# A change to a kernel

A Trainium2 kernel in raw Bass. Each change is traced through the code before it is run; then its result is given, and at the end why.

## The inputs

From the reference program:

~~~python
kernel_name = 'mk_flamingo_gated_d1_seqx_r2_573eb0'
~~~

The reference program's inputs, by name, type and shape:

~~~text
x: float32 [16, 512, 1024]
ctx_2048: float32 [16, 512, 1024]
g_xattn: float32 [1]
g_ffn: float32 [1]
L0_xattn_ssm_kernel: float32 [64, 1024]
L0_xattn_D: float32 [64]
L0_ffn_gate_w: float32 [1024, 7]
L0_ffn_expert_bias: float32 [7]
L0_ffn_shared_w1: float32 [1, 1024, 1024]
L0_ffn_shared_w2: float32 [1, 512, 1024]
L0_ffn_routed_w1: float32 [7, 1024, 1024]
L0_ffn_routed_w2: float32 [7, 512, 1024]
~~~

## The kernel

This version passes the check below. Parts that the changes do not touch are left out, as marked.

~~~python
import math
import numpy as np
import concourse.bass as bass
from concourse import mybir
from contextlib import ExitStack
F32 = mybir.dt.float32
F32R = mybir.dt.float32r
I32 = mybir.dt.int32
ALU = mybir.AluOpType
ACT = mybir.ActivationFunctionType
AX = mybir.AxisListType
P = 128
BANK = 512
HD = 8
PAIRS = HD * (HD + 1) // 2
EPS = 1e-5
LN = slice(0, 2)
PAD = 1152
class Pool:
    def __init__(self, nc, ctx, tag):
        self.nc, self.ctx, self.tag = nc, ctx, tag
    def sb(self, name, shape, dt=F32):
        return self.ctx.enter_context(self.nc.sbuf_tensor(f"{self.tag}_{name}", shape, dt))
    def ps(self, name, shape, dt=F32):
        return self.ctx.enter_context(self.nc.psum_tensor(f"{self.tag}_{name}", shape, dt))
    def sem(self, name):
        return self.ctx.enter_context(self.nc.semaphore(f"{self.tag}_{name}"))
def identity_steps(nc, pool, ident, made):
    nc.gpsimd.memset(ident[:, :], 0.0).then_inc(made, 1)
    pool.wait_ge(made, 1)
    nc.gpsimd.affine_select(out=ident[:, :], in_=ident[:, :], compare_op=ALU.not_equal, fill=1.0,
                            base=0, pattern=[[-1, P]], channel_multiplier=1).then_inc(made, 1)
def prepare_filters(nc, ssm_kernel, D, filt_hi, filt_lo, z_d, out):
    H, L = ssm_kernel.shape
    T = z_d.shape[0] - P
    with ExitStack() as ctx:
# ... lines 37 to 41 left out
        zero = m.sb("zero", [P, L])
# ... lines 43 to 46 left out
        def _(sp):
            sp.wait_ge(cleared, 1)
            sp.dma_start(full[:, P - 1:P - 1 + L], ssm_kernel).then_inc(loaded, 16)
            sp.dma_start(d[:, :], D.rearrange("(h a) -> h a", a=1)).then_inc(loaded, 16)
            sp.wait_ge(zeroed, 1)
            sp.dma_start(z_d[T:T + P, :], zero[:, :]).then_inc(stored, 16)
            sp.dma_start(out[T:T + P, :], zero[:, :]).then_inc(stored, 16)
            sp.wait_ge(split, 1)
            sp.dma_start(filt_hi, hi[:, :].bitcast(F32)).then_inc(stored, 16)
            sp.dma_start(filt_lo, lo[:, :].bitcast(F32)).then_inc(stored, 16)
            sp.wait_ge(stored, 64)
        @block.vector
        def _(dve):
            nc.vector.memset(full[:, :], 0.0).then_inc(cleared, 1)
            nc.vector.memset(zero[:, :], 0.0).then_inc(zeroed, 1)
            dve.wait_ge(loaded, 32)
            nc.vector.tensor_tensor(full[:, P - 1:P], full[:, P - 1:P], d[:, :], ALU.add).then_inc(tapped, 1)
            dve.wait_ge(tapped, 1)
# ... lines 65 to 71 stand in the diff
    G = NT // 2
    E = gate_w.shape[1]
    NB = B // 2
# ... lines 75 to 81 stand in the diff
        return bass.AP(filt.tensor, 0, [[PAD, H], [1, P], [1, L]])
# ... lines 83 to 90 stand in the diff
        kv_hi = [m.sb(f"kv_hi{u}", [P, NT, B, PAIRS], F32R) for u in range(2)]
        kv_lo = [m.sb(f"kv_lo{u}", [P, NT, B, PAIRS], F32R) for u in range(2)]
        tz_hi = [m.sb(f"tz_hi{u}", [P, L], F32R) for u in range(2)]
        tz_lo = [m.sb(f"tz_lo{u}", [P, L], F32R) for u in range(2)]
# ... lines 95 to 153 stand in the diff
        def wait(eng, sem, value):
# ... lines 155 to 319 stand in the diff
                                        kv[:, :, :, :].rearrange("p t b i -> p (t b i)"),
                                        kv_hi[u][:, keys_of(half)].rearrange("p t b i -> p (t b i)").bitcast(F32),
# ... lines 322 to 328 stand in the diff
                for i in range(HD):
                    n = HD - i
                    last = nc.vector.tensor_tensor(prod[:, :, i:HD, i], ys[:, :, off[i]:off[i] + n],
                                                   qs[:, :, i:i + 1].to_broadcast([P, G * B, n]), ALU.mult)
                    if n > 1:
                        last = nc.vector.tensor_tensor(prod[:, :, i, i + 1:HD], ys[:, :, off[i] + 1:off[i] + n],
                                                       qs[:, :, i + 1:HD], ALU.mult)
# ... lines 336 to 357 stand in the diff
            dve.wait_ge(const, 48)
            def step(h, u, ahead, back, back2):
# ... lines 360 to 367 stand in the diff
                if ahead:
# ... lines 369 to 390 stand in the diff
                    wait(pe, y_set, NT * h + a - 1)
                    for c in range(a + 1):
                        for half in range(2):
                            acc = psY[a % 2][:, half, 0:NB * PAIRS]
                            d = (a - c) * P
                            hi = kv_hi[u][:, NT - 1 - c, half * NB:(half + 1) * NB, :].rearrange("p b i -> p (b i)")
                            lo = kv_lo[u][:, NT - 1 - c, half * NB:(half + 1) * NB, :].rearrange("p b i -> p (b i)")
                            nc.tensor.matmul(acc, tz_hi[u][:, d:d + P], hi, start=(c == 0), stop=False)
# ... lines 399 to 464 stand in the diff
    BIG = float(1 << 22)
    with ExitStack() as ctx:
        m = Pool(nc, ctx, "rte")
        raw = m.sb("raw", [P, H, E])
        aff = m.sb("aff", [P, E, H])
        rank = m.sb("rank", [P, E, H])
        cmp = m.sb("cmp", [P, E, H])
        score = m.sb("score", [P, E, H])
        over = m.sb("over", [P, E, H])
        ties = m.sb("ties", [P, E, H])
        scan = [m.sb(f"scan{u}", [P, E, H]) for u in range(2)]
        slot = m.sb("slot", [P, E, H])
        a = m.sb("a", [P, E, H])
# ... lines 478 to 490 left out
        base = m.sb("base", [P, E])
        room = m.sb("room", [P, E])
        ones = m.sb("ones", [P, P])
# ... lines 494 to 498 left out
        before = m.sb("before", [P, P])
# ... lines 500 to 505 left out
        psC = m.ps("psC", [P, E])
        psR = m.ps("psR", [P, E * H])
# ... lines 508 to 512 left out
        def _(sp):
            sp.dma_start(raw[:, :, :], logit_d).then_inc(loaded, 16)
        @block.gpsimd
        def _(pool):
            nc.gpsimd.iota(irow[:, :], [[0, P]], base=0, channel_multiplier=1).then_inc(numbered, 1)
            nc.gpsimd.iota(icol[:, :], [[1, P]], base=0, channel_multiplier=0).then_inc(numbered, 1)
            nc.gpsimd.iota(itok[:, :], [[HD, H]], base=0, channel_multiplier=1).then_inc(numbered, 1)
            nc.gpsimd.iota(iexp[:, :], [[slots, E]], base=0, channel_multiplier=0).then_inc(numbered, 1)
        @block.scalar
        def _(act):
            act.wait_ge(loaded, 16)
            nc.scalar.activation(aff[:, :, :], raw[:, :, :].rearrange("p h e -> p e h"), ACT.Exp,
                                 scale=-1.0).then_inc(negexp, 1)
        @block.tensor
        def _(pe):
            with pe.Fori(0, TALLIES) as i:
                pe.wait_ge(counted, i + 1)
                nc.tensor.matmul(psC[:, :], ones[:, :], count[:, :], start=True, stop=True).then_inc(tallied, 1)
            pe.wait_ge(counted, TALLIES + 1)
            nc.tensor.matmul(psC[:, :], ones[:, :], count[:, :], start=True, stop=True).then_inc(tallied, 1)
            for n, what in enumerate((ties, slot)):
# ... lines 534 to 541 left out
        def _(dve):
            done = [0]
            def link(ins):
                done[0] += 1
                ins.then_inc(dch, 1)
                dve.wait_ge(dch, done[0])
            v = nc.vector
            dve.wait_ge(numbered, 4)
            v.memset(ones[:, :], 1.0)
# ... lines 551 to 585 left out
            with dve.Fori(0, TALLIES) as i:
                def step(ins, n):
                    ins.then_inc(dch, 1)
                    dve.wait_ge(dch, i * STEPS + (linked + n))
# ... lines 590 to 592 left out
                v.tensor_reduce(count[:, :], cmp[:, :, :], AX.X, ALU.add).then_inc(counted, 1)
# ... lines 594 to 603 left out
            v.tensor_reduce(count[:, :], over[:, :, :], AX.X, ALU.add).then_inc(counted, 1)
            dve.wait_ge(tallied, TALLIES + 1)
            link(v.tensor_scalar(room[:, :], psC[:, :], -1.0, float(capacity), ALU.mult, ALU.add))
            def earlier(what, n):
# ... lines 608 to 614 left out
                v.tensor_tensor(scan[0][:, :, :], scan[0][:, :, :], what[:, :, :], ALU.subtract).then_inc(counted, 1)
# ... lines 616 to 653 left out
def experts(nc, zT_d, z_d, slot_of, pay, list_d, g_ffn, shared_w1, shared_w2, routed_w1, routed_w2, out,
            slots, H):
    D, F2 = shared_w1.shape[1:]
    F = F2 // 2
    E = routed_w1.shape[0]
    C, FC = D // P, F // P
    GE = 5
    M = slots // (2 * GE)
    TILES = E * 2 * GE
    GS = H // 2
    HALF = D // 2
    B = P // HD
    T = B * H * HD
    assert slots == 2 * GE * M and M <= P and HALF <= BANK and GS % 2 == 0 and GS >= 6 and E % 2 == 1
    o_rows = out[0:T, :].rearrange("(b h j) l -> h b j l", b=B, j=HD)
    with ExitStack() as ctx:
# ... lines 670 to 685 left out
        ident = m.sb("ident", [P, P])
        g = m.sb("g", [P, 1])
        tg = m.sb("tg", [P, 1])
        lists = m.sb("lists", [M, TILES, 2], I32)
        scale = m.sb("scale", [M, TILES])
# ... lines 691 to 696 left out
        psT = m.ps("psT", [P, 2, BANK])
# ... lines 698 to 706 left out
        z_turned = m.sem("z_turned")
# ... lines 708 to 714 left out
        res_in = [m.sem(f"res_in{t}") for t in range(2)]
# ... lines 716 to 727 left out
        def wait(eng, sem, value):
            if not (isinstance(value, int) and value <= 0):
                eng.wait_ge(sem, value)
# ... lines 731 to 751 left out
        def _(sp):
# ... lines 753 to 765 left out
            def residual(k):
                for t in range(2):
                    wait(sp, stored[t], 16 * k)
                    sp.dma_start(y[t][:, :], o_rows[2 * k + t]).then_inc(res_in[t], 16)
# ... lines 770 to 773 left out
            sp.dma_start(g[:, :], g_ffn.rearrange("(a e) -> a e", a=1).to_broadcast([P, 1])).then_inc(const, 16)
# ... lines 775 to 797 left out
        def _(pool):
            identity_steps(nc, pool, ident, made)
            nc.gpsimd.iota(lists[:, :, 0], [[0, TILES]], base=T, channel_multiplier=1).then_inc(list_made, 1)
            nc.gpsimd.memset(lists[:, :, 1], 0).then_inc(list_made, 1)
            pool.wait_ge(list_init, 16)
            def scatter_column(h):
                for n in range(2):
                    wait(pool, scattered[1 - n], h * 16 + 16 * n)
# ... lines 806 to 828 left out
            def scatter(k):
                r = k - GS
                for t in range(2):
# ... lines 832 to 835 left out
                    nc.gpsimd.indirect_dma_start(out, bass.IndirectOffsetOnAxis(add_i[t][:, 0:1], 0),
                                                 y[t][0:M, :], None, compute_op=ALU.add).then_inc(added, 16)
# ... lines 838 to 852 left out
        def _(act):
            act.wait_ge(const, 16)
            nc.scalar.activation(tg[:, :], g[:, :], ACT.Tanh).then_inc(gate, 1)
            def w1_high(n):
                act.wait_ge(w1_in, 16 * (n + 1))
                for c in range(C):
                    nc.scalar.activation(w1h[:, c, :], raw1[:, c, :], ACT.Copy).then_inc(w1h_set, 1)
            def w2_high(n, c, k):
                if c == 0:
                    act.wait_ge(w2_in, 16 * (n + 1))
                    wait(act, down, 4 * k)
                nc.scalar.activation(w2h[:, c, :], raw2[:, c, :], ACT.Copy).then_inc(w2h_set, 1)
            def split(k, u, t, kind):
                w = width(kind)
                wait(act, up, FC * (k - 1))
                if kind == "shared":
                    act.wait_ge(z_in[t], 16 * (k + 1))
                    nc.scalar.activation(zh[u][:, :, t * w:(t + 1) * w],
                                         zin[t][:, :].rearrange("p (c n) -> p c n", c=C), ACT.Copy).then_inc(zh_set, 1)
                else:
                    act.wait_ge(z_turned, 2 * (k - GS) + (t + 1))
                    nc.scalar.activation(zh[u][:, :, t * w:(t + 1) * w].rearrange("p (b c) n -> p b c n", b=2),
                                         psT[:, :, 0:C // 2 * w].rearrange("p b (c n) -> p b c n", n=w),
                                         ACT.Copy).then_inc(zh_set, 1)
            def swish(k, j, w):
                act.wait_ge(up, FC * k + (j + 1))
                wait(act, gated, FC * k + (j - 1))
                nc.scalar.activation(act_s[j % 2][:, 0:2 * w], ps1[j % 2][:, 1, 0:2 * w], ACT.Silu).then_inc(silu, 1)
            def high(k, u, j, w):
                act.wait_ge(gated, FC * k + (j + 1))
                wait(act, down, 4 * (k - 1))
                nc.scalar.activation(hh[u][:, j, 0:2 * w], hid[j % 2][:, 0:2 * w], ACT.Copy).then_inc(hh_set, 1)
# ... lines 885 to 919 left out
        def _(dve):
            def w1_low(n, c):
                dve.wait_ge(w1h_set, C * n + (c + 1))
                nc.vector.tensor_tensor(w1l[:, c, :], raw1[:, c, :], w1h[:, c, :].bitcast(F32),
                                        ALU.subtract).then_inc(w1l_set, 1)
            def w2_low(n, c):
                dve.wait_ge(w2h_set, FC * n + (c + 1))
                nc.vector.tensor_tensor(w2l[:, c, :], raw2[:, c, :], w2h[:, c, :].bitcast(F32),
                                        ALU.subtract).then_inc(w2l_set, 1)
            def split(k, u, t, kind):
                w = width(kind)
                dve.wait_ge(zh_set, 2 * k + (t + 1))
                if kind == "shared":
                    nc.vector.tensor_tensor(zl[u][:, :, t * w:(t + 1) * w],
                                            zin[t][:, :].rearrange("p (c n) -> p c n", c=C),
                                            zh[u][:, :, t * w:(t + 1) * w].bitcast(F32),
                                            ALU.subtract).then_inc(zl_set, 1)
                else:
                    nc.vector.tensor_tensor(zl[u][:, :, t * w:(t + 1) * w].rearrange("p (b c) n -> p b c n", b=2),
                                            psT[:, :, 0:C // 2 * w].rearrange("p b (c n) -> p b c n", n=w),
                                            zh[u][:, :, t * w:(t + 1) * w].rearrange("p (b c) n -> p b c n", b=2).bitcast(F32),
                                            ALU.subtract).then_inc(zl_set, 1)
            def gate_up(k, j, w):
                dve.wait_ge(silu, FC * k + (j + 1))
                wait(dve, hl_set, FC * k + (j - 1))
                nc.vector.tensor_tensor(hid[j % 2][:, 0:2 * w], ps1[j % 2][:, 0, 0:2 * w],
                                        act_s[j % 2][:, 0:2 * w], ALU.mult).then_inc(gated, 1)
            def low(k, u, j, w):
                dve.wait_ge(hh_set, FC * k + (j + 1))
                nc.vector.tensor_tensor(hl[u][:, j, 0:2 * w], hid[j % 2][:, 0:2 * w],
                                        hh[u][:, j, 0:2 * w].bitcast(F32), ALU.subtract).then_inc(hl_set, 1)
            def result(k, t, half, kind):
                dve.wait_ge(down, 4 * k + (2 * t + half + 1))
                cols = slice(half * HALF, (half + 1) * HALF)
                if kind == "shared":
                    dve.wait_ge(res_in[t], 16 * k + 16)
                    nc.vector.scalar_tensor_tensor(out=y[t][:, cols], in0=ps2[t][:, half, 0:HALF], scalar=tg[:, 0:1],
                                                   in1=y[t][:, cols], op0=ALU.mult, op1=ALU.add).then_inc(y_set, 1)
                else:
                    r = k - GS
                    dve.wait_ge(y_free, 2 * r + (t + 1))
                    nc.vector.tensor_scalar(y[t][0:M, cols], ps2[t][0:M, half, 0:HALF],
                                            scale[:, bass.ds(2 * r + t, 1)], None, ALU.mult).then_inc(y_set, 1)
# ... lines 963 to 968 left out
            def group(k, u, n, i, kind, next_kind):
                w = width(kind)
                first = isinstance(i, int) and i == 0
# ... lines 972 to 981 left out
            def after_shared():
                results(GS - 1, "shared", 1, list(range(C // 2, C)))
                dve.wait_ge(list_in, 16)
                nc.vector.tensor_scalar(scale[:, :], lists[:, :, 1].bitcast(F32), tg[0:M, 0:1], None,
                                        ALU.mult).then_inc(scaled, 1)
                dve.wait_ge(scaled, 1)
            def after(n, k, u, last):
                results(k, "routed", n + 1, [] if last else list(range(C // 2, C)))
# ... lines 990 to 996 left out
        def _(pe):
            def turn(k, t):
# ... lines 999 to 1001 left out
                for c in range(C):
                    cc = c % (C // 2)
                    last = nc.tensor.transpose(psT[:, c // (C // 2), cc * M:(cc + 1) * M],
                                               zin[t][0:M, c * P:(c + 1) * P], ident[0:M, 0:M])
                last.then_inc(z_turned, 1)
            def first_product(k, u, j, w):
                wait(pe, gated, FC * k + (j - 1))
                for b in range(2):
                    acc = ps1[j % 2][:, b, 0:2 * w]
                    cols = slice(b * F + j * P, b * F + (j + 1) * P)
                    for c in range(C):
                        nc.tensor.matmul(acc, w1h[:, c, cols], zh[u][:, c, 0:2 * w], start=(c == 0), stop=False)
                        nc.tensor.matmul(acc, w1h[:, c, cols], zl[u][:, c, 0:2 * w], start=False, stop=False)
                        last = nc.tensor.matmul(acc, w1l[:, c, cols], zh[u][:, c, 0:2 * w],
                                                start=False, stop=(c == C - 1))
                last.then_inc(up, 1)
            def second_product(k, u, w):
                pe.wait_ge(hh_set, FC * k + FC)
                pe.wait_ge(hl_set, FC * k + FC)
                for t in range(2):
                    rows = slice(t * w, (t + 1) * w)
                    for half in range(2):
                        wait(pe, y_set, 4 * k - 4 + (2 * t + half + 1))
                        acc = ps2[t][0:w, half, 0:HALF]
                        cols = slice(half * HALF, (half + 1) * HALF)
                        for f in range(FC):
                            nc.tensor.matmul(acc, hh[u][:, f, rows], w2h[:, f, cols], start=(f == 0), stop=False)
                            nc.tensor.matmul(acc, hh[u][:, f, rows], w2l[:, f, cols], start=False, stop=False)
                            last = nc.tensor.matmul(acc, hl[u][:, f, rows], w2h[:, f, cols],
                                                    start=False, stop=(f == FC - 1))
                        last.then_inc(down, 1)
            def group(k, u, n, i, kind, next_kind):
                w = width(kind)
                if isinstance(i, int) and i == 0:
# ... lines 1036 to 1038 left out
                pe.wait_ge(zl_set, 2 * k + 2)
                for j in range(FC):
                    first_product(k, u, j, w)
                    if next_kind == "routed" and j % 2 == 0:
                        turn(k + 1, j // 2)
                if not (isinstance(i, int) and i == 0):
                    if i == 1:
                        pe.wait_ge(w2h_set, FC * n + FC)
                        pe.wait_ge(w2l_set, FC * n + FC)
                    second_product(k - 1, 1 - u, w)
            def after_shared():
                second_product(GS - 1, 1, P)
            def after(n, k, u, last):
# ... lines 1052 to 1058 stand in the diff
    capacity = max(1, T // E)
    slots = -(-capacity // 10) * 10
    def scratch(name, shape, dt=F32):
        return nc.dram_tensor(name, shape, dt).ap()
    filt_hi, filt_lo = scratch("filt_hi", (H, PAD)), scratch("filt_lo", (H, PAD))
    z_d = scratch("z_d", (T + P, L))
    zT_d = scratch("zT_d", (H, P, L // P, P))
# ... lines 1066 to 1092 stand in the diff
    return np.ascontiguousarray(r.results[0]["out_0"][:B * S].reshape(B, S, L))
~~~

## The check

Each version is built for the chip and then run in the instruction-level simulator with its race detector on. The run must end, and the outputs must be finite and agree with the reference within bounds. A version can fail by a data race, a semaphore race, a deadlock, NaN or inf, wrong values, a read of memory that it has not written, or a refusal by the build. The simulator fills memory that was never written with NaN and refuses most reads of bytes that still belong to an earlier tile.

## Change 1, to the kernel above

~~~diff
--- before.py
+++ after.py
@@ -65,7 +65,7 @@
             nc.vector.tensor_copy(hi[:, :], full[:, :]).then_inc(rounded, 1)
             dve.wait_ge(rounded, 1)
             nc.vector.tensor_tensor(lo[:, :], full[:, :], hi[:, :].bitcast(F32), ALU.subtract).then_inc(split, 1)
-def gated_conv(nc, x, ctx_rev, g_xattn, gate_w, expert_bias, filt_hi, filt_lo, z_d, zT_d, logit_d, out):
+def gated_conv(nc, x, xT, cT, g_xattn, gate_w, expert_bias, filt_hi, filt_lo, z_d, zT_d, logit_d, out):
     B, S, L = x.shape
     H = S // HD
     NT = L // P
@@ -75,7 +75,6 @@
     assert B * HD == P and H % 2 == 0 and H >= 6
     off = [sum(HD - r for r in range(i)) for i in range(HD)]
     x_rows = x.rearrange("b (h j) l -> h b j l", j=HD)
-    c_rows = ctx_rev.rearrange("b (h j) l -> h b j l", j=HD)
     z_rows = z_d[0:B * S, :].rearrange("(b h j) l -> h b j l", b=B, j=HD)
     o_rows = out[0:B * S, :].rearrange("(b h j) l -> h b j l", b=B, j=HD)
     def toeplitz(filt):
@@ -83,8 +82,7 @@
     t_hi, t_lo = toeplitz(filt_hi), toeplitz(filt_lo)
     with ExitStack() as ctx:
         m = Pool(nc, ctx, "att")
-        xq = m.sb("xq", [P, L])
-        cn = m.sb("cn", [P, L])
+        xn = m.sb("xn", [P, L])
         kT = m.sb("kT", [P, NT, B, HD])
         qT = [m.sb(f"qT{u}", [P, NT, B, HD]) for u in range(2)]
         kv = m.sb("kv", [P, G, B, PAIRS])
@@ -95,59 +93,60 @@
         y = [m.sb(f"y{u}", [P, NT, B, PAIRS]) for u in range(2)]
         prod = m.sb("prod", [P, G * B, HD, HD])
         oT = m.sb("oT", [P, NT, B * HD])
-        x1 = [m.sb(f"x1_{u}", [P, L]) for u in range(2)]
-        z = [m.sb(f"z{u}", [P, L]) for u in range(2)]
-        zT = m.sb("zT", [P, NT, P])
+        x1 = m.sb("x1", [P, L])
+        z = m.sb("z", [P, L])
+        zT = [m.sb(f"zT{u}", [P, NT, P]) for u in range(2)]
         ident = m.sb("ident", [P, P])
+        ones = m.sb("ones", [P, P])
         gw = m.sb("gw", [P, NT, E])
         bias = m.sb("bias", [P, E])
         g = m.sb("g", [P, 1])
         tg = m.sb("tg", [P, 1])
-        st = m.sb("st", [P, 2, 6])
-        mv = m.sb("mv", [P, 2])
-        rstd = m.sb("rstd", [P, 1])
-        st2 = m.sb("st2", [P, 2, 6])
-        mv2 = m.sb("mv2", [P, 2])
-        rstd2 = m.sb("rstd2", [P, 1])
         eps = m.sb("eps", [P, 1])
         minus_half = m.sb("minus_half", [P, 1])
         logit = m.sb("logit", [P, H, E])
+        stats = [m.sb(f"stats{k}", [P, 2, 6]) for k in range(2)]
+        mv = [m.sb(f"mv{k}", [P, 2]) for k in range(2)]
+        root = [m.sb(f"root{k}", [P, 2]) for k in range(2)]
+        diag = [m.sb(f"diag{k}", [P, 2, P]) for k in range(2)]
+        spread = [m.sb(f"spread{k}", [P, 2, P]) for k in range(2)]
+        minus = m.sb("minus", [P, 1])
         psY = [m.ps(f"psY{u}", [P, 2, BANK]) for u in range(2)]
-        psT = m.ps("psT", [P, NT * P])
         psO = m.ps("psO", [P, L])
+        psB = m.ps("psB", [P, 2, 2 * P])
+        psL = m.ps("psL", [P, E])
         const = m.sem("const")
         made = m.sem("made")
+        oned = m.sem("oned")
         gate = m.sem("gate")
         passed = m.sem("passed")
-        x_in, c_in = m.sem("x_in"), m.sem("c_in")
+        xn_in, kT_in, x1_in = m.sem("xn_in"), m.sem("kT_in"), m.sem("x1_in")
+        xT_in = [m.sem(f"xT_in{u}") for u in range(2)]
+        rT_in = [m.sem(f"rT_in{u}") for u in range(2)]
         tz_in = [m.sem(f"tz_in{u}") for u in range(2)]
-        res_in = [m.sem(f"res_in{u}") for u in range(2)]
-        z_out = [m.sem(f"z_out{u}") for u in range(2)]
-        x1_out = [m.sem(f"x1_out{u}") for u in range(2)]
-        zT_out = m.sem("zT_out")
-        l_out = m.sem("l_out")
-        c_turned = m.sem("c_turned")
-        q_turned = m.sem("q_turned")
-        z_turned = m.sem("z_turned")
+        z_out, x1_out, l_out = m.sem("z_out"), m.sem("x1_out"), m.sem("l_out")
+        zT_out = [m.sem(f"zT_out{u}") for u in range(2)]
         o_turned = m.sem("o_turned")
         y_done = m.sem("y_done")
         l_done = m.sem("l_done")
-        kT_set = m.sem("kT_set")
-        qT_set = m.sem("qT_set")
-        zT_set = m.sem("zT_set")
+        spread_done = [m.sem(f"spread_done{k}") for k in range(2)]
+        spread_set = [m.sem(f"spread_set{k}") for k in range(2)]
         y_set = m.sem("y_set")
         hi_set = m.sem("hi_set")
+        z_set = m.sem("z_set")
+        minus_set = m.sem("minus_set")
         kv_set = m.sem("kv_set")
+        rooted = [m.sem(f"rooted{k}") for k in range(2)]
+        q_set = m.sem("q_set")
+        zT_set = m.sem("zT_set")
         lo_set = m.sem("lo_set")
-        ln1 = m.sem("ln1")
-        ln2 = m.sem("ln2")
-        root1 = m.sem("root1")
-        root2 = m.sem("root2")
+        told = [m.sem(f"told{k}") for k in range(2)]
         multiplied = m.sem("multiplied")
         summed = m.sem("summed")
+        x1_set = m.sem("x1_set")
+        x1T_set = m.sem("x1T_set")
         l_set = m.sem("l_set")
-        LN1 = 4
-        LN2 = 5
+        ROOT = 5
         block = ctx.enter_context(nc.Block())
         def keys_of(half):
             return slice((1 - half) * G, (2 - half) * G)
@@ -155,165 +154,213 @@
             if not (isinstance(value, int) and value <= 0):
                 eng.wait_ge(sem, value)
         def steady(eng, step):
-            step(0, 0, True, False, False)
-            step(1, 1, True, True, False)
-            with eng.Fori(1, H // 2 - 1) as pair:
+            for h in range(4):
+                step(h, h % 2, True, h >= 1, h >= 2)
+            with eng.Fori(2, H // 2 - 1) as pair:
                 h = 2 * pair
                 step(h, 0, True, True, True)
                 step(h + 1, 1, True, True, True)
             step(H - 2, 0, True, True, True)
             step(H - 1, 1, False, True, True)
+        def uses(n, u):
+            return 8 * (n - u) + 16
         @block.sync
         def _(sp):
             sp.dma_start(gw[:, :, :], gate_w.rearrange("(c p) e -> p c e", p=P)).then_inc(const, 16)
             sp.dma_start(bias[:, :], expert_bias.rearrange("(a e) -> a e", a=1).to_broadcast([P, E])).then_inc(const, 16)
             sp.dma_start(g[:, :], g_xattn.rearrange("(a e) -> a e", a=1).to_broadcast([P, 1])).then_inc(const, 16)
-            def load_x(h):
-                wait(sp, q_turned, h)
-                sp.dma_start(xq[:, :], x_rows[h]).then_inc(x_in, 16)
-            def load_c(h):
-                wait(sp, c_turned, h)
-                sp.dma_start(cn[:, :], c_rows[h]).then_inc(c_in, 16)
+            def load_stats(h):
+                wait(sp, told[0], 3 * h - 1)
+                sp.dma_start(xn[:, :], x_rows[h]).then_inc(xn_in, 16)
+            def load_keys(h):
+                wait(sp, kv_set, 2 * h)
+                sp.dma_start(kT[:, :, :, :].rearrange("p t b i -> p t (b i)"), cT[h]).then_inc(kT_in, 16)
+            def load_queries(h, u):
+                wait(sp, multiplied, 2 * (h - 1))
+                sp.dma_start(qT[u][:, :, :, :].rearrange("p t b i -> p t (b i)"), xT[h]).then_inc(xT_in[u], 16)
             def load_filter(h, u):
                 wait(sp, y_done, NT * (h - 1))
                 sp.dma_start(tz_hi[u][:, :].bitcast(F32), t_hi[h]).then_inc(tz_in[u], 16)
                 sp.dma_start(tz_lo[u][:, :].bitcast(F32), t_lo[h]).then_inc(tz_in[u], 16)
-            load_c(0)
-            load_x(0)
+            def load_residual_T(h, u):
+                if not (isinstance(h, int) and h < 2):
+                    sp.wait_ge(zT_out[u], uses(h - 2, u))
+                    sp.wait_ge(l_done, h - 1)
+                sp.dma_start(zT[u][:, :, :], xT[h]).then_inc(rT_in[u], 16)
+            def load_residual(h):
+                wait(sp, x1_out, 16 * h)
+                wait(sp, z_set, h)
+                sp.dma_start(x1[:, :], x_rows[h]).then_inc(x1_in, 16)
+            def store_x1(h):
+                sp.wait_ge(x1_set, h + 1)
+                sp.dma_start(o_rows[h], x1[:, :]).then_inc(x1_out, 16)
+            def store_z(h):
+                sp.wait_ge(z_set, h + 1)
+                sp.dma_start(z_rows[h], z[:, :]).then_inc(z_out, 16)
+            def store_zT(h, u):
+                sp.wait_ge(zT_set, 2 * h + 2)
+                sp.dma_start(zT_d[h], zT[u][:, :, :]).then_inc(zT_out[u], 16)
+            load_keys(0)
             load_filter(0, 0)
-            load_c(1)
+            load_stats(0)
+            load_keys(1)
             def step(h, u, ahead, back, back2):
+                if back2:
+                    store_x1(h - 2)
                 if ahead:
-                    load_x(h + 1)
                     load_filter(h + 1, 1 - u)
+                load_queries(h, u)
+                if ahead:
+                    load_stats(h + 1)
+                if back:
+                    load_residual_T(h - 1, 1 - u)
                 if back2:
-                    sp.wait_ge(x1_out[u], 8 * (h - u))
-                sp.dma_start(x1[u][:, :], x_rows[h]).then_inc(res_in[u], 16)
-                if back2:
-                    sp.wait_ge(zT_set, h - 1)
-                    sp.dma_start(zT_d[h - 2], zT[:, :, :]).then_inc(zT_out, 16)
+                    store_zT(h - 2, u)
+                    store_z(h - 2)
+                if back:
+                    load_residual(h - 1)
                 if not (isinstance(h, int) and h >= H - 2):
-                    load_c(h + 2)
-                if back:
-                    sp.wait_ge(ln2, LN2 * h - (LN2 - 1))
-                    sp.dma_start(o_rows[h - 1], x1[1 - u][:, :]).then_inc(x1_out[1 - u], 16)
-                    sp.wait_ge(ln2, LN2 * h)
-                    sp.dma_start(z_rows[h - 1], z[1 - u][:, :]).then_inc(z_out[1 - u], 16)
+                    load_keys(h + 2)
             steady(sp, step)
-            sp.wait_ge(ln2, LN2 * H)
-            sp.dma_start(o_rows[H - 1], x1[1][:, :]).then_inc(x1_out[1], 16)
-            sp.dma_start(z_rows[H - 1], z[1][:, :]).then_inc(z_out[1], 16)
-            for h in (H - 2, H - 1):
-                sp.wait_ge(zT_set, h + 1)
-                sp.dma_start(zT_d[h], zT[:, :, :]).then_inc(zT_out, 16)
+            store_x1(H - 2)
+            load_residual_T(H - 1, 1)
+            store_zT(H - 2, 0)
+            store_z(H - 2)
+            load_residual(H - 1)
+            store_x1(H - 1)
+            store_zT(H - 1, 1)
+            store_z(H - 1)
             sp.wait_ge(l_set, H)
             sp.dma_start(logit_d, logit[:, :, :]).then_inc(l_out, 16)
             for u in range(2):
-                sp.wait_ge(x1_out[u], 8 * H)
-                sp.wait_ge(z_out[u], 8 * H)
-            sp.wait_ge(zT_out, 16 * H)
+                sp.wait_ge(zT_out[u], 8 * H)
+            sp.wait_ge(x1_out, 16 * H)
+            sp.wait_ge(z_out, 16 * H)
             sp.wait_ge(l_out, 16)
         @block.gpsimd
         def _(pool):
             identity_steps(nc, pool, ident, made)
             nc.gpsimd.memset(eps[:, :], EPS).then_inc(made, 1)
             nc.gpsimd.memset(minus_half[:, :], -0.5).then_inc(made, 1)
+            nc.gpsimd.memset(ones[:, :], 1.0).then_inc(oned, 1)
             pool.wait_ge(made, 4)
-            def root(var, r, done, value, sem, n):
-                pool.wait_ge(done, value)
-                nc.gpsimd.tensor_tensor(r[:, :], var, eps[:, :], ALU.add).then_inc(sem, 1)
-                pool.wait_ge(sem, 2 * n + 1)
-                nc.gpsimd.tensor_tensor(r[:, :], r[:, :], minus_half[:, :], ALU.pow).then_inc(sem, 1)
-            def pairs(h, halves):
-                pool.wait_ge(kT_set, h + 1)
-                for half in halves:
-                    wait(pool, lo_set, 2 * h + half)
-                    wait(pool, hi_set, 2 * h + half)
-                    ks = kT[:, keys_of(half)].rearrange("p t b i -> p (t b) i")
-                    dst = kv[:, :, :, :].rearrange("p t b i -> p (t b) i")
-                    for i in range(HD):
-                        last = nc.gpsimd.tensor_tensor(dst[:, :, off[i]:off[i] + HD - i], ks[:, :, i:HD],
-                                                       ks[:, :, i:i + 1].to_broadcast([P, G * B, HD - i]), ALU.mult)
-                    last.then_inc(kv_set, 1)
-            pairs(0, [0])
-            root(mv[:, 1:2], rstd, ln1, LN1 - 1, root1, 0)
-            pairs(0, [1])
+            def roots(k, h):
+                def link(ins, n):
+                    ins.then_inc(rooted[k], 1)
+                    pool.wait_ge(rooted[k], ROOT * h + n)
+                pool.wait_ge(told[k], 3 * h + 3)
+                wait(pool, spread_done[k], h)
+                if k == 1:
+                    wait(pool, z_set, h)
+                link(nc.gpsimd.tensor_tensor(root[k][:, 0:1], mv[k][:, 1:2], eps[:, :], ALU.add), 1)
+                link(nc.gpsimd.tensor_tensor(root[k][:, 0:1], root[k][:, 0:1], minus_half[:, :], ALU.pow), 2)
+                link(nc.gpsimd.tensor_tensor(root[k][:, 1:2], mv[k][:, 0:1], root[k][:, 0:1], ALU.mult), 3)
+                for n in range(2):
+                    nc.gpsimd.tensor_scalar(diag[k][:, n, :], ident[:, :], root[k][:, n:n + 1], None,
+                                            ALU.mult).then_inc(rooted[k], 1)
+            def pairs(h, half):
+                pool.wait_ge(kT_in, 16 * h + 16)
+                wait(pool, lo_set, 2 * h + half)
+                wait(pool, hi_set, 2 * h + half)
+                ks = kT[:, keys_of(half)].rearrange("p t b i -> p (t b) i")
+                dst = kv[:, :, :, :].rearrange("p t b i -> p (t b) i")
+                for i in range(HD):
+                    last = nc.gpsimd.tensor_tensor(dst[:, :, off[i]:off[i] + HD - i], ks[:, :, i:HD],
+                                                   ks[:, :, i:i + 1].to_broadcast([P, G * B, HD - i]), ALU.mult)
+                last.then_inc(kv_set, 1)
+            def normalise(t, k, done, h):
+                pool.wait_ge(spread_set[k], h + 1)
+                for n, op in enumerate((ALU.mult, ALU.subtract)):
+                    nc.gpsimd.tensor_tensor(t, t, spread[k][:, n:n + 1, :].to_broadcast([P, NT, P]), op).then_inc(done, 1)
+                    pool.wait_ge(done, 2 * h + (n + 1))
+            def queries(h, u):
+                pool.wait_ge(xT_in[u], uses(h, u))
+                normalise(qT[u][:, :, :, :].rearrange("p t b i -> p t (b i)"), 0, q_set, h)
+            def z_turned(h, u):
+                pool.wait_ge(x1T_set, h + 1)
+                normalise(zT[u][:, :, :], 1, zT_set, h)
+            roots(0, 0)
+            pairs(0, 0)
+            pairs(0, 1)
             def step(h, u, ahead, back, back2):
+                if back2:
+                    roots(1, h - 2)
                 if ahead:
-                    pairs(h + 1, [0])
-                    root(mv[:, 1:2], rstd, ln1, LN1 * (h + 2) - 1, root1, h + 1)
-                    pairs(h + 1, [1])
-                if back:
-                    root(mv2[:, 1:2], rstd2, ln2, LN2 * h - 1, root2, h - 1)
+                    pairs(h + 1, 0)
+                if back2:
+                    z_turned(h - 2, u)
+                if ahead:
+                    pairs(h + 1, 1)
+                queries(h, u)
+                if ahead:
+                    roots(0, h + 1)
             steady(pool, step)
-            root(mv2[:, 1:2], rstd2, ln2, LN2 * H - 1, root2, H - 1)
+            for h in (H - 2, H - 1):
+                roots(1, h)
+                z_turned(h, h % 2)
         @block.scalar
         def _(act):
             act.wait_ge(const, 48)
             nc.scalar.activation(tg[:, :], g[:, :], ACT.Tanh).then_inc(gate, 1)
-            def keys(h):
-                act.wait_ge(c_turned, h + 1)
-                wait(act, kv_set, 2 * h)
-                nc.scalar.activation(kT[:, :, :, :].rearrange("p t b i -> p (t b i)"), psT[:, :], ACT.Copy).then_inc(kT_set, 1)
-            def queries(h, u):
-                act.wait_ge(q_turned, h + 1)
-                wait(act, multiplied, 2 * (h - 1))
-                nc.scalar.activation(qT[u][:, :, :, :].rearrange("p t b i -> p (t b i)"), psT[:, :], ACT.Copy).then_inc(qT_set, 1)
+            def spread_out(k, h):
+                act.wait_ge(spread_done[k], h + 1)
+                if k == 0:
+                    wait(act, q_set, 2 * h)
+                else:
+                    wait(act, zT_set, 2 * h)
+                nc.scalar.activation(spread[k][:, :, :], psB[:, k, :].rearrange("p (n r) -> p n r", n=2),
+                                     ACT.Copy).then_inc(spread_set[k], 1)
+            def normal(h):
+                act.wait_ge(rooted[1], ROOT * h + 3)
+                nc.scalar.activation(minus[:, :], root[1][:, 1:2], ACT.Copy, scale=-1.0).then_inc(minus_set, 1)
+                act.wait_ge(minus_set, h + 1)
+                wait(act, z_out, 16 * h)
+                nc.scalar.activation(z[:, :], x1[:, :], ACT.Identity, bias=minus[:, 0:1],
+                                     scale=root[1][:, 0:1]).then_inc(z_set, 1)
             def high(h, u, half):
                 act.wait_ge(kv_set, 2 * h + half + 1)
                 wait(act, y_done, NT * (h - 1))
                 nc.scalar.activation(kv_hi[u][:, keys_of(half)].rearrange("p t b i -> p (t b i)"),
                                      kv[:, :, :, :].rearrange("p t b i -> p (t b i)"), ACT.Copy).then_inc(hi_set, 1)
-            def z_turn(h):
-                act.wait_ge(z_turned, h + 1)
-                wait(act, l_done, h)
-                wait(act, zT_out, 16 * h)
-                nc.scalar.activation(zT[:, :, :].rearrange("p t n -> p (t n)"), psT[:, :], ACT.Copy).then_inc(zT_set, 1)
             def conv_out(h, u, a):
                 act.wait_ge(y_done, NT * h + a + 1)
                 if a == 0:
                     wait(act, multiplied, 2 * (h - 1))
                 nc.scalar.activation(y[u][:, a].rearrange("p (c b) i -> p c (b i)", c=2),
                                      psY[a % 2][:, :, 0:NB * PAIRS], ACT.Copy).then_inc(y_set, 1)
-            keys(0)
             high(0, 0, 0)
             high(0, 0, 1)
-            queries(0, 0)
             def step(h, u, ahead, back, back2):
-                if ahead:
-                    keys(h + 1)
                 for a in range(3):
                     conv_out(h, u, a)
-                if back2:
-                    z_turn(h - 2)
                 if ahead:
                     high(h + 1, 1 - u, 0)
+                if back2:
+                    normal(h - 2)
+                    spread_out(1, h - 2)
                 conv_out(h, u, 3)
+                spread_out(0, h)
+                conv_out(h, u, 4)
                 if ahead:
                     high(h + 1, 1 - u, 1)
-                for a in range(4, NT - 1):
+                for a in range(5, NT):
                     conv_out(h, u, a)
-                if ahead:
-                    queries(h + 1, 1 - u)
-                conv_out(h, u, NT - 1)
             steady(act, step)
-            z_turn(H - 2)
-            z_turn(H - 1)
+            for h in (H - 2, H - 1):
+                normal(h)
+                spread_out(1, h)
         @block.vector
         def _(dve):
-            def norm(src, stats, mean_var, r, dst, done, base, root):
+            def tell(k, h, src):
+                wait(dve, rooted[k], ROOT * h - (ROOT - 3))
                 for c in range(2):
-                    last = nc.vector.bn_stats(stats[:, c, :], src[:, c * (L // 2):(c + 1) * (L // 2)])
-                    last.then_inc(done, 1)
-                dve.wait_ge(done, base + 2)
+                    nc.vector.bn_stats(stats[k][:, c, :], src[:, c * (L // 2):(c + 1) * (L // 2)]).then_inc(told[k], 1)
+                dve.wait_ge(told[k], 3 * h + 2)
                 dve.sem_inc(passed, 1)
-                nc.vector.bn_aggr(mean_var[:, :], stats[:, :, :].rearrange("p a b -> p (a b)")).then_inc(done, 1)
-                dve.wait_ge(*root)
-                nc.vector.tensor_scalar(dst[:, :], src[:, :], mean_var[:, 0:1], r[:, 0:1],
-                                        ALU.subtract, ALU.mult).then_inc(done, 1)
-            def query_norm(h):
-                dve.wait_ge(x_in, 16 * (h + 1))
-                norm(xq, st, mv, rstd, xq, ln1, LN1 * h, (root1, 2 * h + 2))
+                nc.vector.bn_aggr(mv[k][:, :], stats[k][:, :, :].rearrange("p a b -> p (a b)")).then_inc(told[k], 1)
+            def tell_x(h):
+                dve.wait_ge(xn_in, 16 * h + 16)
+                tell(0, h, xn)
             def low(h, u, half):
                 dve.wait_ge(hi_set, 2 * h + half + 1)
                 nc.vector.tensor_tensor(kv_lo[u][:, keys_of(half)].rearrange("p t b i -> p (t b i)"),
@@ -322,7 +369,7 @@
                                         ALU.subtract).then_inc(lo_set, 1)
             def combine(h, u, half):
                 dve.wait_ge(y_set, NT * h + G * (half + 1))
-                dve.wait_ge(qT_set, h + 1)
+                dve.wait_ge(q_set, 2 * h + 2)
                 wait(dve, summed, 2 * h + half)
                 ys = y[u][:, half * G:(half + 1) * G].rearrange("p t b i -> p (t b) i")
                 qs = qT[u][:, half * G:(half + 1) * G].rearrange("p t b i -> p (t b) i")
@@ -336,22 +383,26 @@
                 last.then_inc(multiplied, 1)
                 dve.wait_ge(multiplied, 2 * h + half + 1)
                 wait(dve, o_turned, h)
+                wait(dve, x1T_set, h)
                 nc.vector.tensor_reduce(oT[:, half * G:(half + 1) * G, :].rearrange("p t (b j) -> p (t b) j", j=HD),
                                         prod[:, :, :, :], AX.X, ALU.add).then_inc(summed, 1)
-            def residual(h, u, sem_turn):
+            def residual(h, u):
+                dve.wait_ge(summed, 2 * h + 2)
+                dve.wait_ge(rT_in[u], uses(h, u))
+                nc.vector.scalar_tensor_tensor(out=zT[u][:, :, :].rearrange("p t n -> p (t n)"),
+                                               in0=oT[:, :, :].rearrange("p t n -> p (t n)"), scalar=tg[:, 0:1],
+                                               in1=zT[u][:, :, :].rearrange("p t n -> p (t n)"),
+                                               op0=ALU.mult, op1=ALU.add).then_inc(x1T_set, 1)
                 dve.wait_ge(o_turned, h + 1)
-                dve.wait_ge(res_in[u], sem_turn)
-                nc.vector.scalar_tensor_tensor(out=x1[u][:, :], in0=psO[:, :], scalar=tg[:, 0:1], in1=x1[u][:, :],
-                                               op0=ALU.mult, op1=ALU.add).then_inc(ln2, 1)
-                dve.wait_ge(ln2, LN2 * h + 1)
-                if not (isinstance(h, int) and h < 2):
-                    dve.wait_ge(z_out[u], sem_turn - 16)
-                    dve.wait_ge(z_turned, h - 1)
-                norm(x1[u], st2, mv2, rstd2, z[u], ln2, LN2 * h + 1, (root2, 2 * h + 2))
+                dve.wait_ge(x1_in, 16 * h + 16)
+                nc.vector.scalar_tensor_tensor(out=x1[:, :], in0=psO[:, :], scalar=tg[:, 0:1], in1=x1[:, :],
+                                               op0=ALU.mult, op1=ALU.add).then_inc(x1_set, 1)
+                dve.wait_ge(x1_set, h + 1)
+                tell(1, h, x1)
             def logits(h):
                 dve.wait_ge(l_done, h + 1)
-                nc.vector.tensor_tensor(logit[:, h, :], psO[:, 0:E], bias[:, :], ALU.add).then_inc(l_set, 1)
-            query_norm(0)
+                nc.vector.tensor_tensor(logit[:, h, :], psL[:, 0:E], bias[:, :], ALU.add).then_inc(l_set, 1)
+            tell_x(0)
             low(0, 0, 0)
             low(0, 0, 1)
             dve.wait_ge(gate, 1)
@@ -360,8 +411,6 @@
                 if back:
                     combine(h - 1, 1 - u, 0)
                 if ahead:
-                    query_norm(h + 1)
-                if ahead:
                     low(h + 1, 1 - u, 0)
                 if back:
                     combine(h - 1, 1 - u, 1)
@@ -369,22 +418,24 @@
                     low(h + 1, 1 - u, 1)
                 if back2:
                     logits(h - 2)
+                if ahead:
+                    tell_x(h + 1)
                 if back:
-                    residual(h - 1, 1 - u, 8 * (h + u) if not isinstance(h, int) else 16 * ((h - 1) // 2 + 1))
+                    residual(h - 1, 1 - u)
             steady(dve, step)
             combine(H - 1, 1, 0)
             combine(H - 1, 1, 1)
             logits(H - 2)
-            residual(H - 1, 1, 8 * H)
+            residual(H - 1, 1)
             logits(H - 1)
         @block.tensor
         def _(pe):
-            def conv(h, u, tiles, first_use):
+            def conv(h, u, tiles):
                 for a in tiles:
                     if a == 0:
                         pe.wait_ge(hi_set, 2 * h + 1)
                         pe.wait_ge(lo_set, 2 * h + 1)
-                        pe.wait_ge(tz_in[u], first_use)
+                        pe.wait_ge(tz_in[u], 2 * uses(h, u))
                     if a == G:
                         pe.wait_ge(hi_set, 2 * h + 2)
                         pe.wait_ge(lo_set, 2 * h + 2)
@@ -399,66 +450,45 @@
                             nc.tensor.matmul(acc, tz_hi[u][:, d:d + P], lo, start=False, stop=False)
                             last = nc.tensor.matmul(acc, tz_lo[u][:, d:d + P], hi, start=False, stop=(c == a))
                     last.then_inc(y_done, 1)
-            def turn_all(dst, src):
-                for t in range(NT):
-                    last = nc.tensor.transpose(dst[:, t * P:(t + 1) * P], src[:, t * P:(t + 1) * P], ident[:, :])
-                return last
-            def turn_c(h):
-                pe.wait_ge(c_in, 16 * (h + 1))
-                wait(pe, qT_set, h)
-                turn_all(psT, cn).then_inc(c_turned, 1)
-            def turn_q(h):
-                pe.wait_ge(ln1, LN1 * (h + 1))
-                pe.wait_ge(kT_set, h + 1)
-                if not (isinstance(h, int) and h < 3):
-                    pe.wait_ge(zT_set, h - 2)
-                turn_all(psT, xq).then_inc(q_turned, 1)
-            def turn_z(h, zu, k_uses, q_uses):
-                pe.wait_ge(ln2, LN2 * (h + 1))
-                pe.wait_ge(kT_set, k_uses)
-                pe.wait_ge(qT_set, q_uses)
-                wait(pe, zT_set, h)
-                turn_all(psT, z[zu]).then_inc(z_turned, 1)
+            def spread_in(k, h):
+                pe.wait_ge(rooted[k], ROOT * h + ROOT)
+                wait(pe, spread_set[k], h)
+                nc.tensor.matmul(psB[:, k, :], ones[:, :], diag[k][:, :, :].rearrange("p n r -> p (n r)"),
+                                 start=True, stop=True).then_inc(spread_done[k], 1)
             def turn_o(h):
                 pe.wait_ge(summed, 2 * (h + 1))
-                wait(pe, l_set, h)
-                wait(pe, ln2, LN2 * (h - 1) + 1)
+                wait(pe, x1_set, h)
                 for t in range(NT):
                     last = nc.tensor.transpose(psO[:, t * P:(t + 1) * P], oT[:, t, :], ident[:, :])
                 last.then_inc(o_turned, 1)
-            def logits(h):
-                pe.wait_ge(zT_set, h + 1)
-                pe.wait_ge(ln2, LN2 * h + 1)
+            def logits(h, u):
+                pe.wait_ge(zT_set, 2 * h + 2)
                 wait(pe, l_set, h)
                 for t in range(NT):
-                    last = nc.tensor.matmul(psO[:, 0:E], zT[:, t, :], gw[:, t, :], start=(t == 0), stop=(t == NT - 1))
+                    last = nc.tensor.matmul(psL[:, 0:E], zT[u][:, t, :], gw[:, t, :], start=(t == 0), stop=(t == NT - 1))
                 last.then_inc(l_done, 1)
             pe.wait_ge(made, 2)
+            pe.wait_ge(oned, 1)
             pe.wait_ge(const, 48)
-            turn_c(0)
-            turn_q(0)
             def step(h, u, ahead, back, back2):
-                uses = 32 * (h // 2 + 1) if isinstance(h, int) else 16 * (h - u) + 32
-                if ahead:
-                    turn_c(h + 1)
-                conv(h, u, range(0, 3), uses)
+                conv(h, u, range(0, 3))
                 if back2:
-                    turn_z(h - 2, u, h + 2 if ahead else h + 1, h + 1)
-                conv(h, u, range(3, 5), uses)
+                    spread_in(1, h - 2)
+                conv(h, u, range(3, 4))
+                spread_in(0, h)
+                conv(h, u, range(4, 6))
                 if back2:
-                    logits(h - 2)
-                conv(h, u, range(5, NT - 1), uses)
-                if ahead:
-                    turn_q(h + 1)
+                    logits(h - 2, u)
+                conv(h, u, range(6, NT - 1))
                 if back:
                     turn_o(h - 1)
-                conv(h, u, range(NT - 1, NT), uses)
+                conv(h, u, range(NT - 1, NT))
             steady(pe, step)
-            turn_z(H - 2, 0, H, H)
-            logits(H - 2)
+            spread_in(1, H - 2)
+            logits(H - 2, 0)
             turn_o(H - 1)
-            turn_z(H - 1, 1, H, H)
-            logits(H - 1)
+            spread_in(1, H - 1)
+            logits(H - 1, 1)
 def route(nc, logit_d, slot_of, pay, capacity, slots, H):
     E = logit_d.shape[2]
     S = H * HD
@@ -1052,7 +1082,7 @@
                 second_product(k, u, M)
             pe.wait_ge(made, 2)
             schedule(pe, group, after_shared, after)
-def build(nc, x, ctx_rev, g_xattn, g_ffn, ssm_kernel, D, gate_w, expert_bias, shared_w1, shared_w2,
+def build(nc, x, xT, cT, g_xattn, g_ffn, ssm_kernel, D, gate_w, expert_bias, shared_w1, shared_w2,
           routed_w1, routed_w2, out):
     B, S, L = x.shape
     H, T, E = S // HD, B * S, gate_w.shape[1]
@@ -1066,27 +1096,30 @@
     logit_d = scratch("logit_d", (P, H, E))
     list_d = scratch("list_d", (E * slots + P, 2), I32)
     prepare_filters(nc, ssm_kernel, D, filt_hi, filt_lo, z_d, out)
-    gated_conv(nc, x, ctx_rev, g_xattn, gate_w, expert_bias, filt_hi, filt_lo, z_d, zT_d, logit_d, out)
+    gated_conv(nc, x, xT, cT, g_xattn, gate_w, expert_bias, filt_hi, filt_lo, z_d, zT_d, logit_d, out)
     with (nc.sbuf_tensor("slot_of", [P, H, 2], I32) as slot_of,
           nc.sbuf_tensor("pay", [P, H, 2, 2], I32) as pay):
         route(nc, logit_d, slot_of, pay, capacity, slots, H)
         experts(nc, zT_d, z_d, slot_of, pay, list_d, g_ffn, shared_w1, shared_w2, routed_w1, routed_w2,
                 out, slots, H)
-_INS = ["x", "ctx_2048", "g_xattn", "g_ffn", "L0_xattn_ssm_kernel", "L0_xattn_D", "L0_ffn_gate_w",
+_INS = ["x", "xT", "cT", "g_xattn", "g_ffn", "L0_xattn_ssm_kernel", "L0_xattn_D", "L0_ffn_gate_w",
         "L0_ffn_expert_bias", "L0_ffn_shared_w1", "L0_ffn_shared_w2", "L0_ffn_routed_w1", "L0_ffn_routed_w2"]
+def head_tiles(a):
+    B, S, L = a.shape
+    return a.reshape(B, S // HD, HD, L // P, P).transpose(1, 4, 3, 0, 2).reshape(S // HD, P, L // P, B * HD)
 def kernel(**inputs):
     import concourse.bacc as bacc
     from concourse.bass_utils import run_bass_kernel_spmd
     nc = bacc.Bacc("TRN2", target_bir_lowering=False, num_devices=1)
+    laid = {name: np.asarray(a) for name, a in inputs.items()}
+    laid["xT"] = head_tiles(laid["x"])
+    laid["cT"] = head_tiles(laid["ctx_2048"][:, :, ::-1])
     arrays, args = {}, []
     for name in _INS:
-        a = np.asarray(inputs[name])
-        if name == "ctx_2048":
-            a = a[:, :, ::-1]
-        a = np.ascontiguousarray(a)
+        a = np.ascontiguousarray(laid[name])
         arrays[f"in_{name}"] = a
         args.append(nc.dram_tensor(f"in_{name}", a.shape, mybir.dt.from_np(a.dtype), kind="ExternalInput").ap())
-    B, S, L = inputs["x"].shape
+    B, S, L = laid["x"].shape
     out = nc.dram_tensor("out_0", (B * S + P, L), F32, kind="ExternalOutput").ap()
     build(nc, *args, out)
     r = run_bass_kernel_spmd(nc, [arrays], core_ids=[0])
~~~

### Trace

1. Hunks in order.
   - `gated_conv` takes `xT, cT`; `c_rows` goes.
   - Buffers: `xn` replaces `xq, cn`. `x1`, `z` become single and `zT` double. New: `ones`, `stats/mv/root/diag/spread` pairs, `minus`.
   - PSUM: `psT` goes; `psB [P, 2, 2*P]` and `psL [P, E]` come.
   - Semaphores are renewed, with `ROOT = 5` and `uses(n, u)`.
   - `steady` now unrolls four steps.
   - SP has new loads and stores. Pool has `roots`, `normalise`, `z_turned`. ACT has `spread_out`, `normal`. DVE has `tell`, `residual`. PE has `spread_in` and `logits` into `psL`.
   - Host: `head_tiles` builds `xT`, `cT`.

2. Sizes. `PAD` 1152 and the range `(6, NT-1)` fit L = 1024, NT = 8, G = 4. PSUM: `psY` 2 x 2 banks, `psO` 4096 bytes = 2 banks, `psB` 2*256*4 = 2048 bytes = 1 bank, `psL` at most 1: eight in all. SBUF per partition: `xq, cn` to `xn` saves 4 KiB, `x1, z` save 8, `zT` adds 4, `ones` 0.5, `diag` 2, `spread` 2: smaller overall. Space closes.

3. Layout. `head_tiles` reshapes to (B, H, HD, NT, P) and transposes (1,4,3,0,2) to H, P, NT, B, HD. This matches `p t (b i)` in `kT`, `qT` and `zT`, and partition (b j) of `x_rows[h]`. `cT` takes the reversed context. Correct.

4. Arithmetic. `diag[k][:, n, :]` is ident times `root[:, n]`, so `ones.T @ diag` puts root of row r in column r of every partition. Column 0 is rstd and column 1 is mean*rstd. `normalise` multiplies, then subtracts. `normal` uses scale rstd and bias -mean*rstd, both `[P,1]` pointers that ACTIVATE takes. GpSimd touches only SBUF: `spread` is ACT's copy. `ones` is written under `oned`, and PE waits `pe.wait_ge(oned, 1)`. Values hold.

5. Do `told`, `rooted` and their buffers hold? `tell(k,h)` gives 3h+1, 3h+2, then waits 3h+2 and gives 3h+3; `roots` waits 3h+3. `mv` is overwritten only after `ROOT*h-3+...`: the line `ROOT * h - (ROOT - 3)` is 5(h-1)+3, which is the multiply that reads the mean. For h = 0 it is -2 and skipped. `diag` is rewritten after `spread_done[k]` >= h. `root[1]` is also read by `normal`, and `wait(pool, z_set, h)` covers that. `spread[0]` waits `q_set` 2h and `spread[1]` waits `zT_set` 2h. All close.

6. Single `x1`, `z`. `load_residual(h)` waits `x1_out` 16h and `z_set` h. `z_set` h implies `rooted[1]` 5(h-1)+3, hence `told[1]` 3h, so the `bn_stats` reads are done too. `normal(h)` waits `z_out` 16h before rewriting `z`. Only one DMA is in flight on each of these semaphores.

7. Double `zT`. `uses(0,0)` = 16, `uses(2,0)` = 32, `uses(1,1)` = 16. `load_residual_T(h,u)` waits `zT_out[u]` for store h-2 and `l_done` h-1 for logits h-2. `z_turned` follows `x1T_set`; the store follows `zT_set` 2h+2. `oT` is held by `o_turned` and `x1T_set`. `qT[u]` reload waits `multiplied` 2(h-1), which is both halves of combine h-2. `tz_in` waits 2*uses = 32 at h = 0 and 64 at h = 2, two DMAs each. These close.

8. Is there a cycle? In step h, Pool runs roots(1,h-2), pairs(h+1,0), z_turned(h-2), pairs(h+1,1), queries(h), roots(0,h+1). roots(1,h-2) needs DVE residual(h-2), the end of DVE step h-1, which needs PE turn_o(h-2) in PE step h-1. z_turned needs ACT `spread_out(1,h-2)`, after `high(h+1,·,0)`, which needs pairs(h+1,0), earlier on Pool. queries(h) needs `spread_out(0,h)`, after conv_out 3, which needs PE tile 3. DVE logits(h-2) needs PE logits after tile 5; tile 5 needs conv_out 3. Start: Pool roots(0,0) needs `load_stats(0)`, issued before `load_keys(1)`, which waits `kv_set` 2. End: SP stores x1(H-2), loads rT(H-1) with `l_done` H-2 from PE step H-1, and so on; `residual(H-1)` meets `turn_o(H-1)`. No cycle.

9. `psO` and `psL`. `turn_o(h)` waits `x1_set` h, after DVE's read of psO. `psL` waits `l_set` h. Both have banks of their own. `psY` alternates two pairs of banks under `y_set`.

10. `psB` holds k = 0 in columns 0-255 and k = 1 in columns 256-511 of one 2 KiB bank, across all four quadrants. Each k guards only itself: `wait(pe, spread_set[k], h)`. Is one k written by PE while ACT reads the other?
    First direction: `spread_in(1,h-2)` against `spread_out(0,h-1)`. ACT runs the latter before conv_out(h-1,4); PE has by then passed tile 2 of h, which waited y_set 8h+1. Ordered.
    Other direction: `spread_in(0,h)` against `spread_out(1,h-2)`. PE runs spread_in(1,h-2), tile 3, spread_in(0,h). Tile 3 waits `NT * h + a - 1` = 8h+2, meaning ACT finished conv_out 1. ACT runs conv_out 2, high, normal, spread_out(1,h-2), conv_out 3. So tile 3 does not wait for the spread_out.

11. Do the other waits of `spread_in(0,h)` cover it? `rooted[0]` 5h+5 comes from `roots(0,h)`, the end of Pool step h-1; the newest k = 1 turn before it is z_turned(h-3), which implies only spread_out(1,h-3). `spread_set[0]` >= h is spread_out(0,h-1), in ACT's previous step. Neither reaches spread_out(1,h-2). At h = 2: PE needs y_set 18, rooted[0] 15 and spread_set[0] 2, while ACT may still be reading `psB[:, 1, :]` for head 0. The first wait that would order them, tile 5's on y_set 8h+4, comes after the write.

12. Does it matter, with columns disjoint? The Trainium skill on PSUM says that a TensorE write and a ScalarE read on one bank and quadrant collide even at disjoint columns, with an error and mostly wrong data, and advises guarding by bank. The data bytes do not overlap, and `start=True` on either half clears bits that no open group needs, so sums stay right. In time, tile 3 is 4*2*3 = 24 matmuls, which usually gives ACT room to finish one short copy; but ACT may first have to finish `high` or `normal`, so the gap is not guaranteed.

13. Weighing. Counts, layout, lifetimes and the wait graph close. The one fault is the shared bank of `psB`, unordered from h = 2 in each step that has `back2`. A checker that judges order by bank reports it; one that looks only at bytes, or only at actual overlap in time, may let it through. The forecast is a PSUM bank conflict, with a sizeable chance of a pass.

Verdict before the run: it fails with a data race (chance of passing: 45 in 100).

### Result

The version failed with a data race.

~~~text
PsumBankConflict: PSUM bank conflict (core 0): Activation READ(att_psB) and the earlier PE WRITE(att_psB) both use PSUM bank 6, partitions 0-31, and nothing orders them: the earlier instruction is PE instruction #504 and engine Activation is only synchronized with PE instructions through #479.
Prior Instruction I-2488 :  PE Matmult wait:S[att_spread_set0]>=2 out=[dt.float32@att_psB_set:[[512, 128], [1, 256]]] in=[dt.float32@att_diag0_set:[[256, 128], [1, 256]], dt.float32@att_ones_set:[[128, 128], [1, 128]]] start_tensor_calc=True stop_tensor_calc=True tile_size=(128, 128) tile_position=(0, 0)  update:S[att_spread_done0]++1
Current Instruction I-986 : ACT Activation wait:S[att_spread_done1]>=1 out=[dt.float32@att_spread1_set:[[256, 128], [1, 256]]] in=[dt.float32@att_psB_set+256:[[512, 128], [1, 256]], 0, 1, 0] func=ActivationFunctionType.Copy  update:S[att_spread_set1]++1
~~~

## Trying a fix

Steps 10 and 11 found it. PE #504, waiting `spread_set0>=2`, is `spread_in(0, 2)`; ACT I-986, waiting `spread_done1>=1`, is `spread_out(1, 0)`, synchronized only through #479, 25 instructions earlier. With PSUM full, the repair must supply a wait for `spread_set[1]` at `h - 1`.

~~~diff
--- before.py
+++ after.py
@@ -454,4 +454,6 @@
                 pe.wait_ge(rooted[k], ROOT * h + ROOT)
                 wait(pe, spread_set[k], h)
+                if k == 0:
+                    wait(pe, spread_set[1], h - 1)
                 nc.tensor.matmul(psB[:, k, :], ones[:, :], diag[k][:, :, :].rearrange("p n r -> p (n r)"),
                                  start=True, stop=True).then_inc(spread_done[k], 1)
~~~

`spread_in(0, h)` now follows `spread_out(1, h - 2)`. Counts -1 and 0 are skipped; the first wait is 1 at h = 2. No cycle follows: that ACT copy needs PE tile 2, `spread_in(1, h - 2)`, and Pool's `roots` and `pairs(h + 1, 0)`, none needing the held write. The opposite direction, tail included, is already ordered by `y_set`. The main risk is a second fault hidden by the early stop; a pass is likely. Chance of passing: 86 in 100.

The patched version passed the check.

The run confirms that a wait on `spread_set[1]` at `h - 1` in `spread_in(0, h)` orders the pair and that no second fault follows; the patched version was not run on a chip. The patch cures the fault. It gives up PE's freedom to write `psB[:, 0, :]` while ACT still has `spread_out(1, h - 2)` to do. The words "must supply a wait" were too strong. With `spread_in(0, h)` placed between tiles 5 and 6, the wait of tile 5 on `y_set` at 8h+4 would already put it after `spread_out(1, h - 2)`. That placement was not run.

## Why change 1 failed

The deciding rule, in the message and the Trainium skill on PSUM: two engines must be ordered per bank and quadrant even at disjoint columns. Before the change `turn_c`, `turn_q` and `turn_z` shared `psT`, while `turn_o` wrote `psO`. On ACT's copies of the other kinds, `turn_c` waited for `qT_set`, `turn_q` for `kT_set` and `zT_set`, and `turn_z` for `kT_set` and `qT_set`. `turn_c` also came after the `zT_set` wait of the `turn_q` before it. The skill says an actual overlap raises `PSUM_COLLISION` and mostly corrupts the read, so a result on the chip can be wrong; the message does not say whether these two overlap in time.

The trace in hindsight. Step 10 decided it, by setting the two halves of `psB` in one bank against tile 3's `NT * h + a - 1`; step 11 closed the remaining waits and named h = 2, the very pair in the message. Recounted: `y_set` 18, `rooted[0]` 15, 24 matmuls in tile 3, and `y_set` 8h+4 at tile 5 all hold. Step 12's "usually gives ACT room" was a guess about timing that the failing run does not bear out: the message lists the matmul as the earlier of the two, so there PE came to its write before ACT's read. The result settles step 13's doubt: the checker judges by bank. The trace named no second fault. Step 8's finding of no cycle fits the patched version, which keeps that schedule and adds only one wait to `spread_in` for `k == 0`.

To carry over. When a change packs two separately guarded PSUM regions into one 2 KiB bank, check that every access by one engine to one region is ordered, in either direction, against each access by another engine to the other region wherever both touch the same 32-partition quadrant. Reads and writes both count, and separate columns do not separate engines.
